# A change to a kernel

A Trainium2 kernel in raw Bass. Each change is traced through the code before it is run; then its result is given, and at the end why.

## The kernel

This version passes the check below. Parts that the changes do not touch are left out, as marked.

~~~python
from contextlib import ExitStack
import concourse.bass as bass
from concourse import mybir
P = 128
D = 256
H = 4
C = D // H
ED = 194
EK = ED // 2
EP = 112
MH = 128
MC = 32
EX = 8
HID = 512
EPS = 1e-5
FEW = 255.0
# ... lines 17 to 23 stand in the diff
I32 = mybir.dt.int32
U8 = mybir.dt.uint8
U32 = mybir.dt.uint32
ALU = mybir.AluOpType
ACT = mybir.ActivationFunctionType
AX = mybir.AxisListType.X
class Record:
    pass
def sizes(n_nodes, n_edges):
    z = Record()
    z.N, z.E = n_nodes, n_edges
    z.NB = -(-n_nodes // P)
    z.NT = -(-n_edges // P)
    z.NT += -(z.NT + z.NB - 1) % 40
    z.NS = z.NT + z.NB - 1
    z.NSP = -(-z.NS // P) * P
    z.U = z.NSP // P
    z.G = z.NSP // 32
    z.NE = -(-(2 * z.NB + EX - 1) // 6) * 6
    z.UB = max(d for d in range(1, 8) if z.NB % d == 0)
    return z
class Stage:
    def __init__(self, nc, name):
        self.nc, self.name, self.ctx, self.sems = nc, name, ExitStack(), []
    def __enter__(self):
        return self
    def __exit__(self, *a):
        self.ctx.close()
        if self.sems:
            self.nc.clear_and_free_semaphores(self.sems)
            self.nc.all_engine_barrier()
    def sb(self, name, shape, dt=F32):
        return self.ctx.enter_context(self.nc.sbuf_tensor(f"{self.name}_{name}", shape, dt))
    def ps(self, name, shape, dt=F32):
        return self.ctx.enter_context(self.nc.psum_tensor(f"{self.name}_{name}", shape, dt))
    def sem(self, name):
        self.sems.append(self.nc.alloc_semaphore(f"{self.name}_{name}"))
        return self.sems[-1]
    def block(self):
        return self.ctx.enter_context(self.nc.Block())
def table(nc, eng, entries, most):
    return nc.values_load_multi_w_load_instructions(
        entries, engines=[eng.engine], min_val=0, max_val=most,
        skip_runtime_bounds_check_because="plan() makes only tiles, blocks and experts that exist, for any dst in range")[1]
def back(j, ring, unroll):
    return ring if j >= ring else j + unroll - max(k for k in range(unroll) if k % ring == j % ring)
def constants(nc, g):
    with Stage(nc, "const") as st:
        s_iota, s_f = st.sem("s_iota"), st.sem("s_cast")
        pi = st.sb("pi", [P, 1], I32)
        fi = st.sb("fi", [P, P], I32)
        block = st.block()
        @block.gpsimd
        def _(pool):
            nc.gpsimd.iota(pi[:, :], [[0, 1]], base=0, channel_multiplier=1).then_inc(s_iota, 1)
            nc.gpsimd.iota(fi[:, :], [[1, P]], base=0, channel_multiplier=0).then_inc(s_iota, 1)
        @block.vector
        def _(dve):
            dve.wait_ge(s_iota, 2)
            nc.vector.tensor_copy(g.part[:, :], pi[:, :]).then_inc(s_f, 1)
            nc.vector.tensor_copy(g.free[:, :], fi[:, :]).then_inc(s_f, 1)
            dve.wait_ge(s_f, 2)
            nc.vector.tensor_scalar(g.ident[:, :], g.free[:, :], g.part[:, 0:1], None, ALU.is_equal)
            nc.vector.memset(g.ones[:, :], 1.0)
def plan(nc, z, g, src_t, dst_t, dst_first):
    U, NSP, NT = z.U, z.NSP, z.NT
    with Stage(nc, "plan") as st:
        first = st.sb("first", [P, NT], I32)
        fblk = st.sb("fblk", [P, NT], I32)
        iot = st.sb("iot", [P, NT], I32)
        cross = st.sb("cross", [P, NT])
        hit = st.sb("hit", [P, NT])
        sidx = st.sb("sidx", [P, U], I32)
        sval = st.sb("sval", [P, U])
        tS = st.sb("tS", [P, U])
        bS = st.sb("bS", [P, U])
        b128 = st.sb("b128", [P, U])
        tI = st.sb("tI", [P, U], I32)
        bI = st.sb("bI", [P, U], I32)
        srcR = st.sb("srcR", [P, U, P], I32)
# ... lines 104 to 116 left out
        pt = st.ps("pt", [P, 2, 4, P])
# ... lines 118 to 163 left out
        def _(dve):
# ... lines 165 to 209 left out
            link(nc.vector.tensor_scalar(g.oc[:, :], r0[:, 0:z.NS:T], g.part[:, 0:1], C ** -0.5, ALU.is_equal, ALU.mult))
# ... lines 211 to 218 left out
def heads(ap, form):
    return ap.rearrange(form, h=H)
def need(eng, sem, value):
    if not isinstance(value, int) or value > 0:
        eng.wait_ge(sem, value)
# ... lines 224 to 241 left out
def nodes(nc, z, g, layer, a):
    UB, NB, one = z.UB, z.NB, layer == 1
    with Stage(nc, f"nodes{layer}") as st:
# ... lines 245 to 252 left out
        den = st.sb("den", [P, UB, H])
        rden = st.sb("rden", [P, UB, H])
# ... lines 255 to 258 left out
        pj = st.ps("pj", [P, 2, 4 * D])
        pT = st.ps("pT", [P, 2, 2 * D])
        pm = st.ps("pm", [P, 2, 4, P])
# ... lines 262 to 272 left out
        LAG = min(2, UB)
# ... lines 274 to 294 left out
        def _(act):
# ... lines 296 to 310 left out
            def keep_mix(i, j):
                b = i * UB + j
                act.wait_ge(s_pj, b + 1)
                nc.scalar.activation(g.kTm[:, bass.ds(b * P, P)], pm[:, j % 2, 0, :], ACT.Copy)
                nc.scalar.activation(g.vm[:, bass.ds(b * P, P)], pm[:, j % 2, 1, :], ACT.Copy).then_inc(s_evm, 1)
# ... lines 316 to 351 left out
        def _(pe):
# ... lines 353 to 360 left out
            def body(i):
                transpose(i, 0)
                for j in range(UB):
# ... lines 364 to 368 left out
                    if one:
                        need(pe, s_evm, b - back(j, 2, UB) + 1)
                        for n in range(2):
                            for c in range(2):
# ... lines 373 to 375 left out
                                nc.tensor.matmul(pm[:, j % 2, n, :], l, r, start=(c == 0), stop=(c == 1))
# ... lines 377 to 383 left out
        def _(dve):
# ... lines 385 to 408 left out
            def divided(i, j):
                need(dve, s_xn, i * UB + j - UB + 1)
                nc.vector.tensor_tensor(hs[:, j, :].rearrange("p (h c) -> p h c", h=H),
                                        heads(g.acc[:, bass.ds(i * UB + j, 1), :], "p o (h k) -> p (o h) k")[:, :, 0:C],
                                        rden[:, j, :].unsqueeze(2).to_broadcast([P, H, C]), ALU.mult).then_inc(s_h1, 1)
# ... lines 414 to 453 left out
def mix(nc, z, g, a):
    UB, NB, N = z.UB, z.NB, z.N
    with Stage(nc, "mix") as st:
# ... lines 457 to 479 left out
        pe_ = st.ps("pe_", [P, 2, 4, P])
        pc = st.ps("pc", [P, 4, P])
        pg = st.ps("pg", [P, 3, 2 * D])
        po = st.ps("po", [P, 2, 2 * D])
# ... lines 484 to 572 left out
            nc.vector.memset(zero[:, :], 0.0).then_inc(s_z, 1)
            if N < NB * P:
                nc.vector.memset(g.kTm[:, N:NB * P], -FAR)
            nc.vector.tensor_reduce(nmax[:, :], g.kTm[:, 0:N], AX, ALU.max, negate=True).then_inc(s_nm, 1)
            n = [0]
            def link(ins):
                n[0] += 1
                ins.then_inc(s_c, 1)
                dve.wait_ge(s_c, n[0])
            dve.wait_ge(s_io, 2)
            link(nc.vector.tensor_scalar(hrow[:, :], hrow[:, :], 5, None, ALU.arith_shift_right))
            link(nc.vector.tensor_scalar(hcol[:, :], hcol[:, :], 5, None, ALU.arith_shift_right))
            link(nc.vector.tensor_copy(rowf[:, :], hrow[:, 0:1]))
            link(nc.vector.tensor_copy(colf[:, :], hcol[:, :]))
            link(nc.vector.tensor_scalar(mask[:, :], colf[:, :], rowf[:, 0:1], MC ** -0.5, ALU.is_equal, ALU.mult))
            def body(i):
                for j in range(UB):
                    b = i * UB + j
                    dve.wait_ge(s_tr, b + 1)
                    need(dve, s_ctx, b - UB + 1)
                    nc.vector.tensor_copy(ek[:, j, :], pe_[:, j % 2, 0, :]).then_inc(s_ek, 1)
            turns(dve, NB // UB, body)
            dve.wait_ge(s_ctx, NB + 1)
            dve.wait_ge(s_eb, NB)
            link(nc.vector.tensor_reduce(esum[:, :], es[:, :], AX, ALU.add))
            link(nc.vector.reciprocal(rsum[:, :], esum[:, :]))
            nc.vector.scalar_tensor_tensor(out=ctxm[:, :], in0=pc[:, 0, :], scalar=rsum[:, 0:1], in1=mask[:, :],
                                           op0=ALU.mult, op1=ALU.mult).then_inc(s_cm, 1)
            dve.wait_ge(s_ct, 1)
            nc.vector.tensor_copy(ctxT[:, :], pc[:, 1, :]).then_inc(s_ctT, 1)
            dve.wait_ge(s_G, 1)
            nc.vector.tensor_copy(G[:, :], pg[:, 0, 0:D]).then_inc(s_Gs, 1)
            dve.wait_ge(s_M, 2)
            nc.vector.tensor_copy(M[:, :, :], pg[:, 1:3, 0:D]).then_inc(s_Ms, 1)
            dve.wait_ge(s_w, 48)
            def out(i):
                for j in range(UB):
                    b = i * UB + j
                    dve.wait_ge(s_x[j], 32 * i + 32)
                    need(dve, s_st[j], 16 * i)
                    link_x = nc.vector.tensor_tensor(xo[:, j, :], xin[:, j, :], bout[:, :], ALU.add)
                    link_x.then_inc(s_z, 1)
                for j in range(UB):
                    b = i * UB + j
                    dve.wait_ge(s_z, b + 2)
                    dve.wait_ge(s_po, b + 1)
                    nc.vector.tensor_tensor(xo[:, j, :], po[:, j % 2, 0:D], xo[:, j, :], ALU.add).then_inc(s_xo, 1)
            turns(dve, NB // UB, out)
def edges(nc, z, g, layer, a):
    NS, NCH = z.NS, z.NS // T
    with Stage(nc, f"edge{layer}") as st:
        We = st.sb("We", [EP, 2, D])
        ea = st.sb("ea", [EP, HT, 2, P])
        kb = st.sb("kb", [P, 2, HT * P], U8)
        npart = st.sb("npart", [P, 1])
        zero = st.sb("zero", [P, 1])
        oht = st.sb("oht", [P, 2, HT * P])
        ix = st.sb("ix", [P, 2, HT], I32)
        kv = st.sb("kv", [P, HT, 2 * D])
        kj = st.sb("kj", [P, 2, 2, D])
        vj = st.sb("vj", [P, RV, D])
        prod = st.sb("prod", [P, 2, 2, D])
        Lc = st.sb("Lc", [P, 2, H, 32])
        pen = st.sb("pen", [P, 2, 2, P])
        wp = st.sb("wp", [P, 2, 2, T])
        FB = st.sb("FB", [P, 2 * P])
        TT = st.sb("TT", [P, 32])
        X = st.sb("X", [P, 32])
        Y = st.sb("Y", [P, 40])
        R = st.sb("R", [P, 1])
        GX = st.sb("GX", [P, 32])
        GY = st.sb("GY", [P, 32])
        F2 = st.sb("F2", [P, P])
        B2 = st.sb("B2", [P, P])
        Df = st.sb("Df", [P, P])
        dl = st.sb("dl", [P, 1])
        mask4 = st.sb("mask4", [P, H])
        Ym = st.sb("Ym", [P, H])
        fn = st.sb("fn", [P, H])
        ex = st.sb("ex", [P, 2, H, 32])
# ... lines 653 to 661 stand in the diff
        s_pen = [st.sem(f"s_pen{h}") for h in range(2)]
        s_we, s_np, s_far, s_oht, s_ix, s_step, s_spare, s_zero, s_none, s_pe, s_kj, s_vj, s_prod, s_red = (
            st.sem(n) for n in ("s_we", "s_np", "s_far", "s_oht", "s_ix", "s_step", "s_spare", "s_zero", "s_none", "s_pe", "s_kj", "s_vj", "s_prod", "s_red"))
        s_oh, s_w, s_ape, s_acc, s_init = (st.sem(n) for n in ("s_oh", "s_w", "s_ape", "s_acc", "s_init"))
        s_resc, s_vinit, s_off, s_abs = (st.sem(n) for n in ("s_resc", "s_vinit", "s_off", "s_abs"))
        s_mt, s_m, s_D, s_et, s_ex, s_Y = (st.sem(n) for n in ("s_mt", "s_m", "s_D", "s_et", "s_ex", "s_Y"))
        NM = 12
        block = st.block()
        def chunks(eng, chunk, after=2):
            for c in range(PEEL):
                chunk(c, c, c // 2, None, False)
# ... lines 673 to 679 stand in the diff
            return not isinstance(c, int) or c < NCH
        def lagged(c, j):
            return not isinstance(c, int) or 0 <= c * T + j - LAG < NS
        def closed(c):
            return not isinstance(c, int) or 0 < c <= NCH
        @block.sync
        def _(sp):
            sp.dma_start(We[:, :, :], a[f"We{layer}"].rearrange("(c p) n -> p c n", p=EP)).then_inc(s_we, 16)
            def keys(half, h):
                need(sp, s_oht, half - 1)
                sp.sem_inc(s_spare, 1)
                sp.dma_start(kb[:, h, :], g.relD[bass.ds(half * HT, HT), :].rearrange("s e -> (s e)").partition_broadcast(P)).then_inc(s_kb[h], 16)
            keys(0, 0)
            def chunk(c, k0, u, kept, more):
                p = k0 % 2
                for j in range(T):
                    s = c * T + j
                    if j % HT == 0:
                        tiles = table(nc, sp, g.tab[0:1, bass.ds(s, HT)], z.NT - 1)
                    if j == 4:
                        keys(2 * c + 1, 1)
                    if j == 14 and (not isinstance(c, int) or c + 1 < NCH):
                        keys(2 * c + 2, 0)
                    if j == 10:
                        need(sp, s_m, NM * (c - 1) - 1)
                        sp.sem_inc(s_spare, 1)
                        for h in range(H):
                            sp.dma_start(pen[32 * h:32 * h + 32, p, :, :], g.penD[bass.ds(c * T, 32), :, :]).then_inc(s_pen[p], 16)
                        sp.dma_start(wp[:, p, :, :], g.whD[:, bass.ds(c * T, T)].partition_broadcast(P)).then_inc(s_pen[p], 16)
                    need(sp, s_pe, s - HT + 1)
                    sp.dma_start(ea[:, j % HT, :, :].rearrange("p c e -> p (c e)"),
                                 a["ea_t"][bass.ds(tiles[j % HT], 1), :, :].rearrange("o p n -> (o p) n")).then_inc(s_ea[j % HT], 16)
            chunks(sp, chunk, after=0)
        @block.gpsimd
        def _(pool):
            nc.gpsimd.memset(zero[:, :], 0.0).then_inc(s_none, 1)
            nc.gpsimd.memset(g.acc[:, 0:AHEAD, :], 0.0).then_inc(s_zero, 1)
            pool.wait_ge(s_none, 1)
            pool.sem_inc(s_step, 1)
            def chunk(c, k0, u, kept, more):
                p = k0 % 2
                for j in range(T):
                    h = j // HT
                    if j % 4 == 2 and (not isinstance(c, int) or 0 <= c * T + j - 14 < NS):
                        if not main(c):
                            pool.wait_ge(s_vj, NS // 2)
                        pool.wait_ge(s_zero, c * (T // 4) + j // 4 - 2)
                        block = table(nc, pool, g.tab[0:1, bass.ds(z.NSP + c * T + j - 14, 1)], z.NB - 1)[0]
                        nc.gpsimd.tensor_copy(g.acc[:, bass.ds(block + 1, AHEAD - 1), :].rearrange("p b n -> p (b n)"),
                                              zero[:, 0:1].to_broadcast([P, (AHEAD - 1) * A])).then_inc(s_zero, 1)
                    if main(c):
                        if j % HT == 0:
                            need(pool, s_vj, (c - 1) * HT + (h + 1) * (HT // 2))
                            nc.gpsimd.tensor_copy(ix[:, h, :], g.srcS[:, bass.ds(c * T + j, HT)]).then_inc(s_ix, 1)
                            pool.wait_ge(s_ix, 2 * c + h + 1)
                            pool.sem_inc(s_step, 1)
                        if j % 2 == 0:
                            need(pool, s_vj, c * HT + j // 2 - 4)
                            pool.sem_inc(s_step, 1)
                        nc.gpsimd.indirect_dma_start(
                            out=kv[:, j % HT, :], out_offset=None, in_=g.kvD,
                            in_offset=bass.IndirectOffsetOnAxis(ap=ix[:, h, j % HT:j % HT + 1].bitcast(U32), axis=0),
                        ).then_inc(s_kv[j % HT], 16)
            chunks(pool, chunk)
        @block.scalar
        def _(act):
            act.wait_ge(s_np, 1)
            def keyed(half, u, h):
                act.wait_ge(s_kb[h], 16 * u + 16)
                need(act, s_pe, (half - 1) * HT)
                nc.scalar.activation(oht[:, h, :], kb[:, h, :], ACT.Abs, bias=npart[:, 0:1]).then_inc(s_far, 1)
                act.wait_ge(s_far, half + 1)
                nc.scalar.activation(oht[:, h, :], oht[:, h, :], ACT.Relu, bias=g.ones[:, 0:1], scale=-1.0).then_inc(s_oht, 1)
            keyed(0, 0, 0)
            def chunk(c, k0, u, kept, more):
                p = k0 % 2
                for j in range(T):
                    if j == 4 and main(c):
                        keyed(2 * c + 1, c, 1)
                    if j == 14 and (not isinstance(c, int) or c + 1 < NCH):
                        keyed(2 * c + 2, c + 1, 0)
                    if j == 15 and closed(c):
                        act.wait_ge(s_et, c)
                        nc.scalar.activation(ex[:, 1 - p, :, 0:T], ET.rearrange("p (h s) -> p h s", h=H)[:, :, 0:T], ACT.Exp, scale=C ** -0.5)
                        nc.scalar.activation(fn[:, :], FM, ACT.Exp, scale=g.oc[:, bass.ds(c - 1, 1)]).then_inc(s_ex, 1)
                    if lagged(c, j):
                        n = c * T + j - LAG
                        x, slot = (p if j < 16 else 1 - p), (p * T + j + 4) % RV
                        k = (j + 4) % T
                        if j == 16:
                            act.wait_ge(s_ex, c)
                        need(act, s_ape, n - 3)
                        if j % 2 == 0:
                            act.wait_ge(s_vj, c * HT + j // 2 - LAG // 2 + 1)
                        for h in range(H):
                            nc.scalar.activation(w[:, j % 4, h * CA:h * CA + C], vj[:, slot, h * C:(h + 1) * C], ACT.Copy,
                                                 scale=ex[:, x, h, k:k + 1])
                        nc.scalar.activation(w[:, j % 4, :].rearrange("p (h k) -> p h k", h=H)[:, :, C], ex[:, x, :, k], ACT.Copy).then_inc(s_w, 1)
            chunks(act, chunk)
        @block.tensor
        def _(pe):
            pe.wait_ge(s_we, 16)
            pe.wait_ge(s_init, 1)
            def chunk(c, k0, u, kept, more):
                p = k0 % 2
                for j in range(T):
                    s = c * T + j
                    if main(c):
                        pe.wait_ge(s_ea[j % HT], 32 * c + 16 * (j // HT) + 16)
                        need(pe, s_prod, c * HT + j // 2 - 1)
                        for k in range(2):
                            nc.tensor.matmul(ps[:, j % 4, 0:D], ea[:, j % HT, k, :], We[:, k, :], start=(k == 0), stop=(k == 1))
                        block = table(nc, pe, g.tab[0:1, bass.ds(z.NSP + s, 1)], z.NB - 1)[0]
                        if j % HT == 0:
                            pe.wait_ge(s_oht, 2 * c + j // HT + 1)
                        nc.tensor.matmul(ps[:, j % 4, D:2 * D], oht[:, j // HT, (j % HT) * P:(j % HT + 1) * P],
                                         g.q[:, bass.ds(block, 1), 0:D].rearrange("p o d -> p (o d)"), start=True, stop=True).then_inc(s_pe, 1)
                    if closed(c):
                        if j == 5:
                            pe.wait_ge(s_red, c * HT)
                            nc.tensor.transpose(MT, Lc[:, 1 - p, :, :].rearrange("p h s -> p (h s)"), g.ident[:, :]).then_inc(s_mt, 1)
                        if j == 13:
                            pe.wait_ge(s_D, c)
                            pe.wait_ge(s_Y, c)
                            need(pe, s_ex, c - 1)
                            nc.tensor.transpose(ET, Df[:, :], g.ident[:, :])
                            nc.tensor.matmul(FM, g.ones[:, :], Ym[:, :], start=True, stop=True).then_inc(s_et, 1)
                    if lagged(c, j):
                        n = c * T + j - LAG
# ... lines 809 to 817 stand in the diff
            nc.vector.tensor_scalar(npart[:, :], g.part[:, :], -1.0, None, ALU.mult).then_inc(s_np, 1)
            n0 = [0]
            def link(ins):
                n0[0] += 1
                ins.then_inc(s_vinit, 1)
                dve.wait_ge(s_vinit, n0[0])
            link(nc.vector.memset(Lc[:, :, :, :], 0.0))
            link(nc.vector.memset(X[:, :], -FAR))
            link(nc.vector.memset(Y[:, :], -FAR))
            link(nc.vector.memset(R[:, :], -FAR))
            for h in range(H):
                link(nc.vector.tensor_scalar(mask4[:, h:h + 1], g.part[:, :], float(32 * h), None, ALU.is_equal))
            nc.vector.sem_inc(s_init, 1)
            dve.wait_ge(s_zero, 1)
            def onehot(m, par):
# ... lines 833 to 846 stand in the diff
                s = 2 * q
                dve.wait_ge(s_prod, c * HT + q + 1)
                if q == 0:
                    need(dve, s_mt, c - 1)
                nc.vector.tensor_reduce(Lc[:, p, :, s:s + 2].rearrange("p h s -> p s h"),
                                        prod[:, q % 2, :, :].rearrange("p s (h k) -> p s h k", h=H), AX, ALU.add).then_inc(s_red, 1)
            def chunk(c, k0, u, kept, more):
                p = k0 % 2
                o = 1 - p
                rev = slice(None, None, -1)
                past = NM * (c - 1)
                def step(k):
                    dve.wait_ge(s_m, past + k)
                here = kept
                for q in range(HT):
                    j = 2 * q
                    both = slice(j % HT, j % HT + 2)
                    bank = slice(j % 4, j % 4 + 2)
                    e = ps[:, bank, 0:D]
                    if here is None and lagged(c, j):
                        here = blocks(c * T + j - LAG)
                    if q == 3 and closed(c):
                        step(2)
                        nc.vector.transpose(TT[:, :], FB[:, 112:144]).then_inc(s_m, 1)
                    if q == 8 and closed(c):
                        dve.wait_ge(s_ex, c)
                        need(dve, s_acc, (c - 1) * T)
                        at = g.acc[:, bass.ds(here[0], 1), :].rearrange("p o (h k) -> p (o h) k", h=H)
                        nc.vector.tensor_tensor(at, at, fn[:, :].unsqueeze(2).to_broadcast([P, H, CA]), ALU.mult).then_inc(s_resc, 1)
# ... lines 876 to 882 stand in the diff
                        dve.wait_ge(s_pe, c * T + j + 2)
                        nc.vector.tensor_tensor(kj[:, q % 2, :, :], kv[:, both, 0:D], e, ALU.add).then_inc(s_kj, 1)
                    if q == 5 and closed(c):
                        step(11)
                        nc.vector.tensor_tensor(Df[:, :], MT, B2[:, :], ALU.subtract).then_inc(s_D, 1)
                        nc.vector.scalar_tensor_tensor(out=dl[:, :], in0=GX[:, 15:16], scalar=B2[:, 0:1], in1=B2[:, 0:1],
                                                       op0=ALU.min, op1=ALU.subtract).then_inc(s_m, 1)
                    if q == 3 and closed(c):
                        step(4)
                        nc.vector.tensor_tensor_scan(X[:, 1:T + 1], wp[:, o, 0, :], TT[:, 0:T], R[:, 0:1], ALU.add, ALU.max).then_inc(s_m, 1)
                        nc.vector.tensor_tensor_scan(Y[:, T - 1::-1], wp[:, o, 1, rev], TT[:, T - 1::-1], -FAR, ALU.add, ALU.max).then_inc(s_m, 1)
                    if main(c):
                        need(dve, s_w, c * T + j - (RV - 2))
                        nc.vector.tensor_tensor(vj[:, p * T + j:p * T + j + 2, :], kv[:, both, D:2 * D], e, ALU.add).then_inc(s_vj, 1)
                    if q == 5 and closed(c):
                        step(12)
                        nc.vector.tensor_scalar(Ym[:, :], mask4[:, :], dl[:, 0:1], None, ALU.mult).then_inc(s_Y, 1)
                    if q == HT - 1 and not more:
                        then = None
                    elif lagged(c, j + 2):
                        then = blocks(c * T + j + 2 - LAG)
                    else:
                        then = None
                    if q == 3 and closed(c):
                        step(6)
                        nc.vector.tensor_copy(R[:, :], X[:, T:T + 1]).then_inc(s_m, 1)
# ... lines 909 to 915 stand in the diff
                        nc.vector.tensor_tensor(prod[:, q % 2, :, :], kj[:, q % 2, :, :], ps[:, bank, D:2 * D], ALU.mult).then_inc(s_prod, 1)
                    if q == 4 and closed(c):
                        step(8)
                        nc.vector.tensor_tensor_scan(F2[:, :], pen[:, o, 0, :], MT, GX[:, 15:16], ALU.add, ALU.max).then_inc(s_m, 1)
                    if q == 0:
                        if isinstance(c, int) and not 0 < c <= NCH:
                            pass
                        else:
                            reduce(c - 1, o, HT - 1)
                    elif main(c):
                        reduce(c, p, q - 1)
                    if j % HT == 0 and lagged(c, j + 6):
                        onehot(2 * c - (3 if j < HT else 2), 1 if j < HT else 0)
                    if q == 4 and closed(c):
                        step(10)
                        nc.vector.tensor_tensor_scan(B2[:, rev], pen[:, o, 1, rev], F2[:, rev], GY[:, 16:17], ALU.add, ALU.max).then_inc(s_m, 1)
                    if closed(c):
                        if q == 2:
                            dve.wait_ge(s_mt, c)
                            dve.wait_ge(s_pen[o], 80 * (u if p else u - 1) + 80)
                            nc.vector.tensor_tensor_scan(FB[:, 0:P], pen[:, o, 0, :], MT, -FAR, ALU.add, ALU.max).then_inc(s_m, 1)
                            nc.vector.tensor_tensor_scan(FB[:, 2 * P - 1:P - 1:-1], pen[:, o, 1, rev], MTr, -FAR, ALU.add, ALU.max).then_inc(s_m, 1)
                            nc.vector.tensor_copy(X[:, 0:1], R[:, :]).then_inc(s_m, 1)
                return here
            chunks(dve, chunk)
            dve.wait_ge(s_acc, NS)
            dve.sem_inc(s_step, 1)
def finish(nc, z, g, a):
    UB, NB = z.UB, z.NB
    with Stage(nc, "fin") as st:
        Wr = st.sb("Wr", [P, 2, EX])
        br = st.sb("br", [P, EX])
        gam = st.sb("gam", [P, D])
        bet = st.sb("bet", [P, D])
        eps = st.sb("eps", [P, 1])
        sk = st.sb("sk", [P, UB, D])
        den = st.sb("den", [P, UB, H])
        rden = st.sb("rden", [P, UB, H])
        x1 = st.sb("x1", [P, UB, D])
        stat = st.sb("stat", [P, UB, 6])
        mv = st.sb("mv", [P, 2, UB, 2])
        sd = st.sb("sd", [P, 2, UB])
        rs = st.sb("rs", [P, 2, UB])
        xa = st.sb("xa", [P, UB, D])
        xn = st.sb("xn", [P, UB, D])
        xg = st.sb("xg", [P, UB, D])
        xT = st.sb("xT", [P, UB, 2, P])
        pT = st.ps("pT", [P, 2, 2 * D])
        pl = st.ps("pl", [P, 2 * D])
        s_w, s_eps, s_c, s_x1, s_mv, s_sd, s_xn, s_tr, s_xT, s_pl, s_lg, s_r, s_step = (
            st.sem(n) for n in ("s_w", "s_eps", "s_c", "s_x1", "s_mv", "s_sd", "s_xn", "s_tr", "s_xT", "s_pl", "s_lg", "s_r", "s_step"))
        s_sk = [st.sem(f"s_sk{j}") for j in range(UB)]
        s_st = [st.sem(f"s_st{j}") for j in range(UB)]
        s_sn = [st.sem(f"s_sn{j}") for j in range(UB)]
        s_raw, s_gm = st.sem("s_raw"), st.sem("s_gm")
        block = st.block()
        @block.sync
        def _(sp):
            sp.dma_start(Wr[:, :, :], a["Wr"].rearrange("(c p) n -> p c n", p=P)).then_inc(s_w, 16)
            for t, n in ((br, "br"), (gam, "gamma"), (bet, "beta")):
                sp.dma_start(t[:, :], a[n].partition_broadcast(P)).then_inc(s_w, 16)
            def body(i):
                for j in range(UB):
                    b = i * UB + j
                    need(sp, s_x1, b - UB + 1)
                    sp.dma_start(sk[:, j, :], g.skipD[bass.ds(b * P, P), :]).then_inc(s_sk[j], 16)
            turns(sp, NB // UB, body)
        @block.scalar
        def _(act):
            act.wait_ge(s_eps, 1)
            def deviation(i, o):
                act.wait_ge(s_mv, 2 * i + o + 1)
                nc.scalar.activation(sd[:, o, :], mv[:, o, :, 1], ACT.Sqrt, bias=eps[:, 0:1]).then_inc(s_sd, 1)
            def tail(i):
                for j in range(UB):
                    b = i * UB + j
                    act.wait_ge(s_tr, b + 1)
                    need(act, s_pl, b - UB + 1)
                    nc.scalar.activation(xT[:, j, :, :], pT[:, j % 2, 0:D].rearrange("p (c m) -> p c m", c=2), ACT.Copy).then_inc(s_xT, 1)
                    act.dma_start(g.xnD[bass.ds(b * P, P), :], xg[:, j, :]).then_inc(s_sn[j], 16)
# ... lines 996 to 1047 left out
        def _(dve):
# ... lines 1049 to 1055 left out
            def body(i):
# ... lines 1057 to 1062 left out
                at = g.acc[:, bass.ds(i * UB, UB), :]
                link(nc.vector.tensor_scalar(den[:, :, :], heads(at, "p b (h k) -> p b h k")[:, :, :, C], 1e-16, None, ALU.add))
# ... lines 1065 to 1067 left out
                for j in range(UB):
                    need(dve, s_st[j], 16 * i)
                    link(nc.vector.tensor_tensor(x1[:, j, :].rearrange("p (h c) -> p h c", h=H),
                                                 heads(at[:, j, :], "p (h k) -> p h k")[:, :, 0:C],
                                                 rden[:, j, :].unsqueeze(2).to_broadcast([P, H, C]), ALU.mult))
# ... lines 1073 to 1104 left out
def route(nc, z, g, a):
    NB, NE = z.NB, z.NE
    with Stage(nc, "route") as st:
# ... lines 1108 to 1117 left out
        both = st.sb("both", [P, NB, EX])
# ... lines 1119 to 1133 left out
        pr = st.ps("pr", [P, 2, 2 * D])
# ... lines 1135 to 1251 left out
def experts(nc, z, g, a):
    UE, NE, KH = 6, z.NE, HID // P
    with Stage(nc, "exp") as st:
# ... lines 1255 to 1260 left out
        pX = st.ps("pX", [P, 2, 2 * D])
        pH = st.ps("pH", [P, 2, HID])
        pT = st.ps("pT", [P, 2, HID])
        pY = st.ps("pY", [P, 2, 2 * D])
# ... lines 1265 to 1428 left out
def build(nc, z, a, out):
# ... lines 1430 to 1450 left out
    with ExitStack() as whole:
# ... lines 1452 to 1460 left out
        with ExitStack() as graph:
# ... lines 1462 to 1464 left out
            g.oc = keep(graph, "oc", [P, z.NS // T])
            plan(nc, z, g, a["src_t"], a["dst_t"], a["dst_first"])
            g.acc = keep(graph, "acc", [P, z.NB + AHEAD, A])
# ... lines 1468 to 1485 left out
def kernel(**inputs):
# ... lines 1487 to 1505 left out
    lay["Wq_mix_T"] = np.ascontiguousarray(lay["W_qkv"][:, :MH].T)
# ... lines 1507 to 1518 left out
~~~

## The check

Each version is built for the chip and then run in the instruction-level simulator with its race detector on. The run must end, and the outputs must be finite and agree with the reference within bounds. A version can fail by a data race, a semaphore race, a deadlock, NaN or inf, wrong values, a read of memory that it has not written, or a refusal by the build. The simulator fills memory that was never written with NaN and refuses most reads of bytes that still belong to an earlier tile.

## Change 1, to the kernel above

~~~diff
--- before.py
+++ after.py
@@ -17,7 +17,7 @@
 FAR = 1e30
 T, HT, LAG, RV = 20, 10, 36, 40
 AHEAD = 5
-PEEL, LOOP = 4, 10
+PEEL, LOOP = 8, 6
 A = D + H
 CA = C + 1
 F32 = mybir.dt.float32
@@ -653,9 +653,9 @@
         oh = st.sb("oh", [P, 2, HT, P])
         w = st.sb("w", [P, 4, A])
         ps = st.ps("ps", [P, 4, 2 * D])
-        pa = st.ps("pa", [P, 2, 2 * D])
-        pm = st.ps("pm", [P, 2, 2 * D])
-        MT, MTr, ET, FM = pm[:, 0, 0:P], pm[:, 0, P - 1::-1], pm[:, 1, 0:P], pm[:, 0, D:D + H]
+        pa = st.ps("pa", [P, 3, 2 * D])
+        pm = st.ps("pm", [P, 2 * D])
+        MT, MTr, ET, FM = pm[:, 0:P], pm[:, P - 1::-1], pm[:, P:2 * P], pm[:, 2 * P:2 * P + H]
         s_ea = [st.sem(f"s_ea{j}") for j in range(HT)]
         s_kv = [st.sem(f"s_kv{j}") for j in range(HT)]
         s_kb = [st.sem(f"s_kb{h}") for h in range(2)]
@@ -673,7 +673,7 @@
             with eng.Fori(0, (NCH - PEEL) // LOOP) as i:
                 kept = None
                 for k in range(LOOP):
-                    kept = chunk(PEEL + LOOP * i + k, k, PEEL // 2 + LOOP // 2 * i + k // 2, kept, k + 1 < LOOP)
+                    kept = chunk(PEEL + LOOP * i + k, PEEL + k, PEEL // 2 + LOOP // 2 * i + k // 2, kept, k + 1 < LOOP)
             for c in range(NCH, NCH + after):
                 chunk(c, c, c // 2, None, False)
         def main(c):
@@ -809,9 +809,9 @@
                         if j % HT == 6:
                             pe.wait_ge(s_oh, 2 * c - (2 if j < HT else 1))
                         pe.wait_ge(s_w, n + 1)
-                        need(pe, s_acc, n - 1)
+                        need(pe, s_acc, n - 2)
                         par = 1 if 6 <= j < 16 else 0
-                        nc.tensor.matmul(pa[:, j % 2, 0:A], oh[:, par, (j + 4) % HT, :], w[:, j % 4, :], start=True, stop=True).then_inc(s_ape, 1)
+                        nc.tensor.matmul(pa[:, (k0 * T + j) % 3, 0:A], oh[:, par, (j + 4) % HT, :], w[:, j % 4, :], start=True, stop=True).then_inc(s_ape, 1)
             chunks(pe, chunk)
         @block.vector
         def _(dve):
@@ -833,14 +833,14 @@
                 need(dve, s_ape, HT * m - HT)
                 nc.vector.tensor_tensor(oh[:, par, :, :], g.free[:, :].unsqueeze(1).to_broadcast([P, HT, P]),
                                         g.relS[:, bass.ds(m * HT, HT)].unsqueeze(2).to_broadcast([P, HT, P]), ALU.is_equal).then_inc(s_oh, 1)
-            def add(c, j, b):
+            def add(c, k0, j, b):
                 n = c * T + j - LAG
                 dve.wait_ge(s_ape, n + 1)
                 need(dve, s_acc, n)
                 at = g.acc[:, bass.ds(b, 1), :].rearrange("p o n -> p (o n)")
                 if j % 4 == 1:
                     dve.wait_ge(s_zero, c * (T // 4) + j // 4 - 7)
-                nc.vector.tensor_tensor(at, at, pa[:, j % 2, 0:A], ALU.add).then_inc(s_acc, 1)
+                nc.vector.tensor_tensor(at, at, pa[:, (k0 * T + j) % 3, 0:A], ALU.add).then_inc(s_acc, 1)
             def blocks(n):
                 return table(nc, dve, g.tab[0:1, bass.ds(z.NSP + n, 2)], z.NB - 1)
             def reduce(c, p, q):
@@ -876,7 +876,7 @@
                     if lagged(c, j):
                         if q == 8:
                             dve.wait_ge(s_resc, c)
-                        add(c, j, here[0])
+                        add(c, k0, j, here[0])
                     if main(c):
                         for k in (j % HT, j % HT + 1):
                             dve.wait_ge(s_kv[k], 32 * c + 16 * (j // HT) + 16)
@@ -909,7 +909,7 @@
                         nc.vector.transpose(GX[:, :], X[:, 0:32]).then_inc(s_m, 1)
                         nc.vector.transpose(GY[:, :], Y[:, 1:33]).then_inc(s_m, 1)
                     if lagged(c, j + 1):
-                        add(c, j + 1, here[1])
+                        add(c, k0, j + 1, here[1])
                     here = then
                     if main(c):
                         dve.wait_ge(s_kj, c * HT + q + 1)
~~~

### Trace

**Step 1. The diff, in order.**
- `PEEL, LOOP = 8, 6`: the split of the chunks.
- `pa` goes from 2 to 3 slots of `2 * D`; `pm` goes from two to one; `MT, MTr, ET, FM` become column ranges of `pm`.
- `chunks`: the loop passes `PEEL + k` as `k0` instead of `k`.
- PE: `need(pe, s_acc, n - 2)` instead of `n - 1`; output slot `(k0 * T + j) % 3`.
- DVE: `add` takes `k0` and reads `(k0 * T + j) % 3`; both callers pass `k0`.

**Step 2. Does PSUM fit?** `2 * D` is 512 fp32, one 2 KiB bank. Before: 4 (`ps`) + 2 + 2 = 8. After: 4 + 3 + 1 = 8. Eight banks exist, so it fits exactly. `FM` ends at column 260 of 512. `pm[:, P - 1::-1]` covers columns 127 to 0, the same reversed view as before. No operand in `pa` or `pm` crosses a bank.

**Step 3. Are all chunks still covered?** The peel runs c = 0..7, the loop has `(NCH - 8) // 6` trips, and the tail starts at `NCH`. Coverage needs NCH - 8 divisible by 6. The old text needed NCH - 4 divisible by 10. `sizes` makes NS a multiple of 40, so NCH is even, but N and E are not printed. Both conditions hold at NCH = 14, 44, 74; they do not both hold at 24, 34, 54, 64. With NCH = 34 the loop would have 4 trips, the last chunk would be 31, and the tail at 34 would wait for increments that chunks 32 and 33 never made. The printed lines cannot settle this. A peel of 8 rather than 4 beside a step of 6 fits NCH ≡ 2 (mod 6), which is what makes the division exact. This stays as residual risk.

**Step 4. Do `k0` and `u` keep their meaning?** In the loop `k0` runs 8..13, so `p = k0 % 2` is 0,1,0,1,0,1. Chunk c = 8 + 6i + k has the same parity, since 8 and 6 are even. The tail starts at c = NCH, which is even, so p = 0 there. `u` is 4 + 3i + k//2; for c = 9, u = 4 = c//2; for c = 14, i = 1 and k = 0 give 7. The waits `16 * u` on `s_kb` style counts and `80 * (...) + 80` on `s_pen` therefore agree. `slot` in ACT uses only `p`, as does `vj[:, p * T + j ...]`. The values agree on every engine because all of them go through `chunks`.

**Step 5. Does the ring of three line up across trips?** PE and DVE use the same expression. Chunk 7, j = 19: 159 % 3 = 0. Chunk 8, j = 0: 160 % 3 = 1. Last loop chunk, k0 = 13, j = 19: 279 % 3 = 0. Next trip, k0 = 8, j = 0: 160 % 3 = 1, while the true index c*T = 280 also gives 1. This follows from LOOP * T = 120, a multiple of 3. In the tail k0 = c; with NCH = 44, 880 % 3 = 1 follows 879 % 3 = 0. The slot is always (c*T + j) % 3, and since LAG = 36 is a multiple of 3, it equals n % 3. Every third item shares a slot, with no break at a boundary. With the old `k` passed in, c = 8 would have given slot 0, which is why the extra `PEEL +` is needed. The index is a Python integer throughout.

**Step 6. Is `n - 2` the right count?** Item n overwrites the slot of item n-3. The add of item n-3 raises `s_acc` to n-2. First trips: n = 0, 1, 2 skip the wait; n = 3 waits for 1, the add of item 0; n = 100 waits for 98, the add of item 97. The matmul then writes its bank while DVE may read the slots of n-1 and n-2, which are other banks. The read side has `dve.wait_ge(s_ape, n + 1)`. No overlap on one bank.

**Step 7. Did the stronger wait protect something else?** `w[:, j % 4]` is guarded by `need(act, s_ape, n - 3)`, met when matmul n-4 is complete. `oh` is guarded by `s_ape` at `HT * m - HT` and by `s_oh`. `ps` slots use `s_prod`: chunk 0 has no lagged work, so that reuse never rested on `s_acc`. `g.acc` updates are serialised by `need(dve, s_acc, n)` inside `add`, and the rescale waits for `(c - 1) * T`, exactly the items before j = 16 of chunk c. Nothing printed leaned on the removed slack.

**Step 8. One bank for `MT`, `ET` and `FM`: can ET's write meet a DVE read of MT?** The Trainium skill's PSUM page says that two engines on one bank and quadrant collide even on different columns. Formerly ET had its own bank. DVE reads MT in both FB scans (q = 2), F2 (q = 4) and Df (q = 5). Df follows `step(11)`, and the `s_m` chain counts the FB scans and F2. PE at j = 13 has `pe.wait_ge(s_D, c)` before the ET transpose, and `s_D` is raised by Df, the last MT reader; B2, dl and Ym read SBUF. This direction closes.

**Step 9. Can the next MT write meet ACT's read of ET or FM?** ACT reads both after `act.wait_ge(s_et, c)` and raises `s_ex` on the FM activation, queued behind the ET one in a strict FIFO. PE's MT transpose in chunk c+1 waits `s_red >= (c + 1) * HT`. The last of those reductions is `reduce(c, o, HT - 1)` at q = 0 of chunk c+1, and DVE passed `dve.wait_ge(s_ex, c)` at q = 8 of chunk c. For c = 1: s_ex 1, then the 20th reduction, then MT. DVE's next MT reads additionally wait for `s_mt`. ACT and DVE therefore never hold the bank together, and the PE write comes after both. The `s_et` increment sits on the FM matmul; matmuls complete in program order, so ET has landed too.

**Step 10. Do start flags damage the neighbours?** `start=True` on FM clears written bits over the whole bank, not data. ET's data remains, and MT, ET and FM are all single-shot, with no partial sum open in that bank. The two-matmul accumulation lives in `ps`, other banks. In `pa` each item is a single shot as well. Values are unaffected.

**Step 11. New deadlock or boundary effects?** No wait was raised; one was lowered. Chunks 4 to 7 now take integer c: `main`, `closed` and `lagged` are true for them (c = 4, j = 0 gives n = 44), as in the loop. `here` is reloaded where `kept` is None, and `then` is dropped only without `more`. The first loop chunk has positive counts everywhere. Chunk bodies emitted remain 8 + 6 + 2 = 16, as 4 + 10 + 2 was, so program size hardly moves.

**Step 12. Weighing.** The riskiest new access is the ET/FM write into MT's bank. It is closed by `pe.wait_ge(s_D, c)` on one side and by the `s_ex` to `s_red` chain on the other. The three-slot ring closes through 120 % 3 = 0 and `need(pe, s_acc, n - 2)`. The one open point is the unseen NCH: if NCH - 8 were not a multiple of 6, semaphore counts in the tail would stall. The constants look chosen to divide, so the forecast is that the version will pass.

Verdict before the run: it passes the check (chance of passing: 84 in 100).

### Result

The version passed the check. It also gave the right result on a Trainium2 chip.

## Why change 1 passed

A near version failed with a data race:

~~~text
PsumBankConflict: PSUM bank conflict (core 0): DVE READ(edge1_pa) and the earlier PE WRITE(edge1_pa) both use PSUM bank 4, partitions 0-31, and nothing orders them: the earlier instruction is PE instruction #1335 and engine DVE is only synchronized with PE instructions through #1331.
Prior Instruction I-13431 :  PE Matmult wait:S[edge1_s_acc]>=R[PE_tmp_13428] out=[dt.float32@edge1_pa_set:[[1536, 128], [1, 260]]] in=[dt.float32@edge1_w_set:[[1040, 128], [1, 260]], dt.float32@edge1_oh_set+512:[[2560, 128], [1, 128]]] start_tensor_calc=True stop_tensor_calc=True tile_size=(128, 128) tile_position=(0, 0)  update:S[edge1_s_ape]++1
[cut]
~~~

From that version to this one:

~~~diff
--- before.py
+++ after.py
@@ -674,5 +674,5 @@
                 kept = None
                 for k in range(LOOP):
-                    kept = chunk(PEEL + LOOP * i + k, k, PEEL // 2 + LOOP // 2 * i + k // 2, kept, k + 1 < LOOP)
+                    kept = chunk(PEEL + LOOP * i + k, PEEL + k, PEEL // 2 + LOOP // 2 * i + k // 2, kept, k + 1 < LOOP)
             for c in range(NCH, NCH + after):
                 chunk(c, c, c // 2, None, False)
~~~

The change could most easily have broken at the handover from the peel to `Fori`. PE writes item n after `need(pe, s_acc, n - 2)`, which shows only that item n-3 has been added, so a slot may return only every third item. `(k0 * T + j) % 3` does that only if `k0` continues from the peel. With `PEEL + k`, chunk 7 ends on 159 % 3 = 0 and chunk 8 starts on 160 % 3 = 1. Each trip advances 120, a multiple of 3.

The near version passed plain `k`. Its chunk 8 starts on slot 0, the slot of item n-1, whose add on DVE may still be reading.

The message names DVE's read and PE's write of `edge1_pa` in bank 4. Its write has no offset in `pa` or `w`, and `oh_set+512`: slot 0, `j % 4` = 0, `par` 0, `(j + 4) % HT` = 4, which is j = 0. Its wait value is a register, so it lies in the loop. That it is the first trip of chunk 8 is likely; the message does not name the trip.

The deciding rule comes from the message, and the Trainium skill's PSUM page agrees: two engines on one bank and quadrant must be ordered.

The trace in hindsight. The forecast was right. Step 5 decided it, with step 6: it found that old `k` "would have given slot 0" at c = 8, the near version's fault, though it did not spell out that item n-1 holds that slot.

Step 4 misreads one wait: the `u` in `16 * u + 16` is the parameter of `keyed`, which is passed 0, `c` or `c + 1`, not the `u` of `chunk`; only the `s_pen` wait uses that one. Step 12 counts FM's write into MT's bank as new, but the old text already had both in `pm[:, 0]`; only ET moved in. Nothing rests on either.

Another slip, in step 11: "Chunk bodies emitted remain 8 + 6 + 2 = 16" is not true of the sync engine, which calls `chunks(sp, chunk, after=0)` and emits 14, before and after. Nothing rests on it.

Step 3 left the division by `LOOP` open, since the sizes are not printed; the pass settles it for the tested input. Steps 8 and 9 rightly close the bank now shared by `MT`, `ET` and `FM`, through `s_D`, `s_ex` and `s_red`.

To carry over. When a PSUM ring's length changes and its index comes from a peeled and looped counter, compute the slot on both sides of peel to loop, trip to trip and loop to tail, and compare the reuse distance with what the writer's semaphore wait proves.
